# A change to a kernel

A Trainium2 kernel in raw Bass. Each change is traced through the code before it is run; then its result is given, and at the end why.

## The inputs

From the reference program:

~~~python
kernel_name = 'mk_macaron_d1_jaxref_r4_7d0880'
~~~

The reference program's inputs, by name, type and shape:

~~~text
L0_attn_x: float32 [2, 2048, 256]
L0_attn_norm1_scale: float32 [256]
L0_attn_norm2_scale: float32 [256]
L0_attn_Wq: float32 [256, 256]
L0_attn_bq: float32 [256]
L0_attn_Wk: float32 [256, 256]
L0_attn_bk: float32 [256]
L0_attn_Wv: float32 [256, 256]
L0_attn_bv: float32 [256]
L0_attn_Wg: float32 [256, 256]
L0_attn_bg: float32 [256]
L0_attn_Wo: float32 [256, 256]
L0_attn_bo: float32 [256]
L0_attn_router_W: float32 [256, 8]
L0_attn_router_b: float32 [8]
L0_attn_W1: float32 [8, 256, 1024]
L0_attn_b1: float32 [8, 1024]
L0_attn_W2: float32 [8, 1024, 256]
L0_attn_b2: float32 [8, 256]
L0_ffn_gate_w: float32 [16, 256]
L0_ffn_up_w: float32 [16, 1024, 256]
L0_ffn_up_b: float32 [16, 1024]
L0_ffn_gw: float32 [16, 1024, 256]
L0_ffn_gb: float32 [16, 1024]
L0_ffn_down_w: float32 [16, 256, 1024]
L0_ffn_down_b: float32 [16, 256]
L0_ffn_sh_gate_w: float32 [512, 256]
L0_ffn_sh_up_w: float32 [512, 256]
L0_ffn_sh_down_w: float32 [256, 512]
~~~

## The kernel

This version passes the check below. Parts that the changes do not touch are left out, as marked.

~~~python
from contextlib import ExitStack
import numpy as np
import concourse.bass as bass
from concourse import mybir
P = 128
ALU = mybir.AluOpType
ACT = mybir.ActivationFunctionType
AX = mybir.AxisListType
# ... lines 9 to 14 stand in the diff
BATCH, SEQ, D = 2, 2048, 256
N = BATCH * SEQ
T = N // P
K = D // P
EPS = 1e-5
FFN_E, FFN_F, FFN_CAP, SHARED_F = 16, 1024, N // 16 * 2, 512
MOE_E, MOE_F, MOE_CAP = 8, 1024, int(1.25 * (8 * 1024 / 8))
HEADS, DK, CHUNK = 16, 16, 64
HALF = P // DK
# ... lines 24 to 30 stand in the diff
C_RESET = C_SLOTHI + 16
C_ROW = C_RESET + T
C_MASK = C_ROW + 1
C_ALL = C_MASK + P + HALF
class Scope(ExitStack):
# ... lines 36 to 39 left out
    def sb(self, name, shape, dt=F32):
        return self.enter_context(self.nc.sbuf_tensor(f"{self.tag}_{name}", shape, dt))
    def ps(self, name, shape=(P, 512), dt=F32):
        return self.enter_context(self.nc.psum_tensor(f"{self.tag}_{name}", list(shape), dt))
    def sem(self, name):
        self.sems.append(self.nc.alloc_semaphore(name=f"{self.tag}_{name}"))
        return self.sems[-1]
# ... lines 47 to 50 left out
class Chain:
    def __init__(self, eng, sem):
        self.eng, self.sem, self.base, self.n = eng, sem, 0, 0
    def at(self, base):
        self.base, self.n = base, 0
    def step(self, ins, apart=False):
        ins.then_inc(self.sem, 1)
        self.n += 1
        if apart:
            wait_apart(self.eng, self.sem, self.base + self.n)
        else:
            self.eng.wait_ge(self.sem, self.base + self.n)
def wait_apart(eng, sem, value):
    eng.wait_ge(sem, value)
    eng.nop(nofuse=True)
# ... lines 66 to 76 left out
        for lag, step in stages:
# ... lines 78 to 87 left out
def norm_and_score(nc, tag, x_in, gate_w, consts, h_rows, x_all, ht_hi, ht_lo, logits, w_dram, w_hi, w_lo):
    E = gate_w.shape[2]
    with Scope(nc, tag) as s:
        ident = s.sb("ident", [P, P])
        gate = s.sb("gate", [P, K, E])
# ... lines 93 to 98 left out
        PIECE = raw.shape[1] // G
# ... lines 100 to 103 left out
        const_in, x_in_s = s.sem("const_in"), [s.sem(f"x_in{b}") for b in range(2)]
# ... lines 105 to 109 left out
        dve_own, pool_own, half_done = s.sem("dve_own"), s.sem("pool_own"), s.sem("half_done")
        block = s.enter_context(nc.Block())
        def group(arr, q, u):
            return arr[:, ds((q * 2 + u) * GT, GT), :]
        def tile(arr, q, u, t):
            return arr[:, ds((q * 2 + u) * GT + t, 1), :].rearrange("p t d -> p (t d)")
# ... lines 116 to 122 stand in the diff
            sp.dma_start(gate[:], gate_w).then_inc(const_in, 16)
            def load(q, u):
                sp.wait_ge(stat_done, q * 2 + (u + 1))
                sp.dma_start(group(x_all, q, u), rows_of(x_in, q, u)).then_inc(x_in_s[u], 16)
            def store(q, u):
                sp.wait_ge(h_done, q * 2 + (u + 3))
                sp.dma_start(rows_of(h_rows, q, u), h[:, u]).then_inc(h_out[u], 16)
            pipelined(sp, G, [(0, load), (1, store)])
            for u in range(2):
                sp.wait_ge(h_out[u], 16 * (G // 2) + 16)
        @block.gpsimd
        def _(pool):
            pool.memset(neg_half[:], -0.5).then_inc(half_done, 1)
            pool.wait_ge(half_done, 1)
            def root(q, u):
                g = q * 2 + u
                wait_apart(pool, stat_done, g + 3)
                wait_apart(pool, h_done, g + 1)
                pool.tensor_scalar(var_eps[:, u], mv[:, u, :, 1], EPS, None, ALU.add).then_inc(pool_own, 1)
                pool.wait_ge(pool_own, g + 1)
                pool.tensor_tensor(rstd[:, u], var_eps[:, u], neg_half[:], ALU.pow).then_inc(rstd_done, 1)
            def weights_low_part(q, u):
                wait_apart(pool, w_hi_done, 1)
                at = ds((q * 2 + u) * PIECE, PIECE)
                pool.tensor_tensor(w_lo[:].rearrange("p f w -> p (f w)")[:, at], raw[:, at],
                                   as_f32(w_hi[:].rearrange("p f w -> p (f w)")[:, at]), ALU.subtract
                                   ).then_inc(w_lo_done, 1)
            pipelined(pool, G, [(0, root), (3, weights_low_part)])
            pool.wait_ge(w_lo_done, G)
        @block.tensor
        def _(pe):
            pe.wait_ge(const_in, 32)
            def turn(q, u):
                g = q * 2 + u
                pe.wait_ge(h_done, g + 3)
                pe.wait_ge(hi_done, g + 1)
                for k in range(K):
                    for t in range(GT):
                        ins = pe.transpose(turned[u][:, k, t * P:(t + 1) * P], h[:, u, t, k * P:(k + 1) * P], ident[:])
                ins.then_inc(turn_done, 1)
            def score(q, u):
                g = q * 2 + u
                pe.wait_ge(ht_done, g + 1)
                pe.wait_ge(logit_done, g + 1)
                for t in range(GT):
                    for k in range(K):
                        ins = pe.matmul(scored[u][:, t, :], ht[:, u, k, t * P:(t + 1) * P], gate[:, k, :],
                                        start=(k == 0), stop=(k == K - 1))
                ins.then_inc(score_done, 1)
            pipelined(pe, G, [(1, turn), (2, score)])
        @block.scalar
        def _(act):
            act.dma_start(raw[:].rearrange("p (f w) -> p f w", f=w_hi.shape[1]),
                          w_dram.rearrange("f p w -> p f w")).then_inc(w_in, 16)
            act.wait_ge(w_in, 16)
            act.copy(w_hi[:].rearrange("p f w -> p (f w)"), raw[:]).then_inc(w_hi_done, 1)
            def copy_turned(q, u):
                g = q * 2 + u
                act.wait_ge(turn_done, g + 3)
                act.wait_ge(score_done, g + 1)
                act.wait_ge(lo_done, g + 1)
                for k in range(K):
                    ins = act.copy(ht[:, u, k, :], turned[u][:, k, :])
                ins.then_inc(ht_done, 1)
                for k in range(K):
                    ins = act.copy(ht_hi[:, k, columns(q, u)], turned[u][:, k, :])
                ins.then_inc(hi_done, 1)
            pipelined(act, G, [(1, copy_turned)])
        @block.vector
        def _(dve):
# ... lines 193 to 231 left out
def shared_and_search(nc, tag, w_hi, w_lo, x_all, ht_hi, ht_lo, logits, low, high, acc_out):
    E = FFN_E
    F_T = SHARED_F // P
    with Scope(nc, tag) as s:
        ones = s.sb("ones", [P, P], BF16)
        at_least = s.sb("at_least", [P, E, T], BF16)
        twice = s.sb("twice", [P, E, T])
        part = s.sb("part", [P, E])
# ... lines 240 to 259 left out
        dve_own = s.sem("dve_own")
        block = s.enter_context(nc.Block())
# ... lines 262 to 268 left out
        def _(sp):
            with sp.Fori(0, G // 2) as i:
                for b in range(2):
                    g = i * 2 + b
                    sp.wait_ge(out_done, g + 2)
                    sp.dma_start(acc_out[ds(g * (GT * P), GT * P), :].rearrange("(t p) d -> p t d", p=P),
                                 out[:, b]).then_inc(out_stored[b], 16)
            for b in range(2):
                sp.wait_ge(out_stored[b], 16 * (G // 2) + 16)
        @block.gpsimd
        def _(pool):
            pool.wait_ge(ends_done, 1)
            pool.partition_all_reduce(ends_all[:].rearrange("p a e -> p (a e)"),
                                      ends[:].rearrange("p a e -> p (a e)"), P,
                                      bass.bass_isa.ReduceOp.max).then_inc(ends_all_done, 1)
            def low_part(n, f):
                pool.wait_ge(act_hi_done, n + 1)
                pool.tensor_tensor(act_lo[:, f % 2], act_f[:, f % 2], as_f32(act_hi[:, f % 2]),
                                   ALU.subtract).then_inc(act_done, 1)
            with pool.Fori(0, G) as g:
                for f in range(F_T):
                    low_part(g * F_T + f, f)
        @block.tensor
        def _(pe):
            pe.wait_ge(ones_done, 1)
            def down(g, n, f):
# ... lines 295 to 297 left out
                for t in range(GT):
                    last = product(pe, ps_down[:, t, :],
# ... lines 300 to 303 left out
            def into(g, f):
                pe.wait_ge(act_done, g * F_T + (f + 1))
                for j, ps in enumerate((ps_gate, ps_up)):
                    for k in range(K):
                        w0 = (j * K + k) * P
                        last = product(pe, ps[f % 2][:], [w[:, f, w0:w0 + P] for w in (w_hi, w_lo)],
# ... lines 310 to 329 left out
        def _(act):
            with act.Fori(0, G // 2) as i:
                for b in range(2):
                    for f in range(F_T):
                        n = (i * 2 + b) * F_T + f
                        act.wait_ge(gu_done, n + 1)
                        act.wait_ge(act_done, n + 1)
                        act.activation(silu[:, f % 2], ps_gate[f % 2][:], ACT.Silu).then_inc(silu_done, 1)
        @block.vector
        def _(dve):
# ... lines 340 to 345 left out
            dve.memset(ones[:], 1.0).then_inc(ones_done, 1)
# ... lines 347 to 349 left out
            dve.tensor_scalar(ends[:, 1], ends[:, 1], -1.0, None, ALU.mult).then_inc(ends_done, 1)
# ... lines 351 to 356 left out
            def compare():
# ... lines 358 to 361 left out
                dve.tensor_copy(part_b[:], part[:]).then_inc(part_done, 1)
# ... lines 363 to 381 left out
            def one(g, b, last):
# ... lines 383 to 392 left out
                for t in range(0, GT, 2):
                    ins = dve.scalar_tensor_tensor(out[:, b, t:t + 2], ps_down[:, t:t + 2, :], 0.5,
                                                   x_all[:, ds(g * GT + t, 2), :], ALU.mult, ALU.add)
                ins.then_inc(out_done, 1)
                if not last:
# ... lines 398 to 407 stand in the diff
    else:
        best, best_i = largest
# ... lines 410 to 477 stand in the diff
            for r in range(ROUNDS):
                flat = sel_b[:, r].rearrange("p e t -> p (e t)")
                pe.wait_ge(sel_done, r + 1)
# ... lines 481 to 507 stand in the diff
                dve.wait_ge(prefix_done, r + 1)
                own.step(dve.tensor_copy(part[:], ps_total[r][:]))
                own.step(dve.tensor_tensor_scan(summed[:].rearrange("p e t -> p (e t)"),
                                                reset[:].rearrange("p e t -> p (e t)"),
                                                part[:].rearrange("p e t -> p (e t)"), 0.0, ALU.mult, ALU.add))
                own.step(dve.tensor_tensor(before[:], summed[:], part[:], ALU.subtract))
                own.step(dve.tensor_tensor(before[:], ps_before[r][:], before[:], ALU.add))
            if expert_chooses:
                own.step(dve.tensor_tensor(sel[:], logits[:], high[:].unsqueeze(2).to_broadcast(by_expert), ALU.is_ge))
                ask(0, sel)
# ... lines 518 to 523 stand in the diff
                left = counts[:].unsqueeze(2).to_broadcast(by_expert)
                own.step(dve.tensor_tensor(part[:], tie_pos[:], left, ALU.is_lt))
                own.step(dve.tensor_tensor(tie[:], tie[:], part[:], ALU.mult))
                own.step(dve.tensor_tensor(sel[:], sel[:], tie[:], ALU.add))
                own.step(dve.tensor_tensor(part[:], tie_pos[:], left, ALU.min))
                own.step(dve.tensor_tensor(pos[:], pos[:], part[:], ALU.add))
# ... lines 530 to 535 stand in the diff
                                               best_f[:, c, :].unsqueeze(1).to_broadcast(by_expert), ALU.is_equal))
                own.step(dve.tensor_tensor(sel[:], gate[:], tie[:], ALU.add))
                ask(0, sel)
                dve.wait_ge(gate_ready, 1)
                own.step(dve.tensor_scalar(share[:, 1], ratio[:], 1.0, None, ALU.add))
                own.step(dve.reciprocal(share[:, 0], share[:, 1]))
                own.step(dve.tensor_tensor(share[:, 1], share[:, 0], ratio[:], ALU.mult))
# ... lines 543 to 594 stand in the diff
    S = F_T * C
    IN = (2 if gated else 1)
    W = IN * K * P + D
    NI = NT // 2
    NMISC = 2 if gated else 1
    ITEM_AT = {4: 0, 6: 1} if gated else {13: 0, 15: 1, 17: 2, 19: 3, 21: 4}
# ... lines 601 to 603 left out
    A_RING = 4
    assert len(ITEM_AT) == NI and S % A_RING == 0 and F_T % RAW_RING == 0 and NI % NMISC == 0
    with Scope(nc, tag) as s:
        ident = s.sb("ident", [P, P])
        raw = s.sb("raw", [P, RAW_RING, W])
# ... lines 609 to 615 stand in the diff
        act_f = s.sb("act_f", [P, 2, 512])
        act_hi, act_lo = s.sb("act_hi", [P, A_RING, 512], F32R), s.sb("act_lo", [P, A_RING, 512], F32R)
        out = s.sb("out", [P, 2, NT, D])
        gcol = s.sb("gcol", [P, 2, NT])
# ... lines 620 to 623 left out
        const_in = s.sem("const_in")
# ... lines 625 to 627 left out
        rows_in, turned, xt_done = s.sem("rows_in"), s.sem("turned"), s.sem("xt_done")
        in_done, silu_done, act_done, down_done = (s.sem(n) for n in ("in_done", "silu_done", "act_done", "down_done"))
        read_out, out_done, scattered = s.sem("read_out"), s.sem("out_done"), s.sem("scattered")
        landed, gates_set = s.sem("landed"), s.sem("gates_set")
        dve_own, pool_own = s.sem("dve_own"), s.sem("pool_own")
        block = s.enter_context(nc.Block())
# ... lines 634 to 641 left out
        def _(sp):
            sp.dma_start(ident[:], consts[:, C_IDENT:C_IDENT + P]).then_inc(const_in, 16)
            def one(e, b, left):
                sp.wait_ge(out_done, e + 1)
                sp.dma_start(bias[:, b], bias_dram[ds(e, 1)].rearrange("e p c -> (e p) c")).then_inc(bias_in[b], 16)
                sp.dma_start(db[:, b], down_bias[ds(e, 1)].to_broadcast([P, D])).then_inc(bias_in[b], 16)
                for f in range(F_T):
                    sp.wait_ge(raw_hi, e * F_T + (f + 1))
                    sp.wait_ge(raw_lo, e * F_T + (f + 1))
                    sp.dma_start(raw[:, f % RAW_RING], w_dram[ds(e * F_T + f, 1)].rearrange("s p w -> (s p) w")
                                 ).then_inc(raw_in[f % RAW_RING], 16)
            experts(sp, one)
        @block.gpsimd
        def _(pool):
            own = Chain(pool, pool_own)
            PER = 2
            def gather(e):
                own.step(pool.tensor_copy(gid[:], gather_ids[:, ds(e, 1), :].rearrange("p e j -> p (e j)")), apart=True)
                for j in range(NT):
                    pool.indirect_dma_start(out=rows[:, j, :], out_offset=None, in_=h_rows,
# ... lines 662 to 667 stand in the diff
            gather(0)
            gather_after(0)
            def one(e, b, left):
# ... lines 671 to 679 left out
                pool.wait_ge(scattered, e * (16 * NT) + 16 * NT)
# ... lines 681 to 683 left out
        def _(pe):
            pe.wait_ge(const_in, 16)
            def turn(e, i):
                if i == 0:
                    pe.wait_ge(rows_in, e * (16 * NT) + 16 * NT)
                pe.wait_ge(xt_done, e * NI + (i + 1))
                for k in range(K):
                    for t in range(2):
                        last = pe.transpose(ps_turn[i % NMISC][:, k, t * P:(t + 1) * P],
                                            rows[:, 2 * i + t, k * P:(k + 1) * P], ident[:])
                last.then_inc(turned, 1)
            def down(e, st):
# ... lines 696 to 699 left out
                for t in range(t0, t1):
                    at = slice((t - t0) * P, (t - t0 + 1) * P)
                    last = product(pe, ps_down[:, t, :], [a[:, st % A_RING, at] for a in (act_hi, act_lo)],
                                   [w[:, f, IN * K * P:] for w in (w_hi, w_lo)],
                                   f == 0 and t % 2 == 0, f == F_T - 1)
                last.then_inc(down_done, 1)
            def into(e, st, b):
# ... lines 707 to 712 left out
                for j in range(IN):
                    for k in range(K):
                        w0 = (j * K + k) * P
                        last = product(pe, ps_in[st % 2][j][:, 0:(t1 - t0) * P],
# ... lines 717 to 719 left out
                last.then_inc(in_done, 1)
# ... lines 721 to 736 left out
        def _(act):
# ... lines 738 to 742 left out
            def hidden(e, st, b):
# ... lines 744 to 749 left out
                dst, func = (silu, ACT.Silu) if gated else (act_f, ACT.Gelu)
# ... lines 751 to 788 left out
        def _(dve):
# ... lines 790 to 798 left out
            def split_rows(e, i, b):
                dve.wait_ge(turned, e * NI + (i + 1))
                at = slice(2 * i * P, (2 * i + 2) * P)
                own.step(dve.tensor_copy(xt_hi[:, b, :, at], ps_turn[i % NMISC][:]))
                dve.tensor_tensor(xt_lo[:, b, :, at], ps_turn[i % NMISC][:], as_f32(xt_hi[:, b, :, at]),
                                  ALU.subtract).then_inc(xt_done, 1)
            def low_part(e, f):
                n = e * F_T + f
                dve.wait_ge(raw_hi, n + (RAW0 + 1))
                dve.tensor_tensor(w_lo[:, f], raw[:, f % RAW_RING], as_f32(w_hi[:, f]), ALU.subtract).then_inc(raw_lo, 1)
# ... lines 809 to 815 left out
            def activate(e, st, b):
# ... lines 817 to 824 left out
                if gated:
                    own.step(dve.scalar_tensor_tensor(act_n, ps_in[st % 2][1][:, 0:n],
                                                      bias[:, b, F_T + f:F_T + f + 1], silu[:, st % 2, 0:n],
                                                      ALU.add, ALU.mult))
# ... lines 829 to 835 stand in the diff
                dve.wait_ge(read_out, e * C + (c + 1 + READ0))
                for j in range(*CH[c]):
                    ins = dve.scalar_tensor_tensor(out[:, b, j, :], db[:, b], gcol[:, b, j:j + 1], out[:, b, j, :],
                                                   ALU.mult, ALU.add)
                if st == S - 1:
                    ins.then_inc(out_done, 1)
# ... lines 842 to 847 stand in the diff
                activate(0, st, 0)
                next_slice(0, st, 1)
            first = own.n
# ... lines 851 to 863 stand in the diff
                        activate(e + 1, st, 1 - b)
                        next_slice(e + 1, st, left - 1)
                    if S - LAG + st >= S - C:
                        add_bias(e, S - LAG + st, b)
# ... lines 868 to 880 stand in the diff
            w_hi, w_lo = (s2.sb(n, [P, SHARED_F // P, 2 * K * P + D], F32R) for n in ("w_hi", "w_lo"))
# ... lines 882 to 889 stand in the diff
    HW = P + HALF
    with Scope(nc, tag) as s:
        ident, mask = s.sb("ident", [P, P]), s.sb("mask", [P, HW])
# ... lines 893 to 916 left out
        const_in, w_hi_done, w_lo_done, set_up = (s.sem(n) for n in ("const_in", "w_hi_done", "w_lo_done", "set_up"))
# ... lines 918 to 931 left out
        block = s.enter_context(nc.Block())
        N_CONST = 8
        def row(arr, q, u):
# ... lines 935 to 938 left out
        def _(sp):
            def load(q, u):
                sp.wait_ge(a_done, q * 2 + (u + 1))
                sp.dma_start(row(x_all, q, u), rows_of(x_in, q, u)).then_inc(x_in_s[u], 16)
            def store(q, u):
                sp.wait_ge(total_done, q * 2 + (u + 1))
                sp.dma_start(rows_of(acc, q, u), row(x_all, q, u)).then_inc(stored[u], 16)
            pipelined(sp, T, [(10, store), (0, load)])
            for u in range(2):
                sp.wait_ge(stored[u], 16 * Q)
        @block.gpsimd
        def _(pool):
# ... lines 951 to 970 left out
            def rotate(q, u):
# ... lines 972 to 976 left out
                dst = rot_b[:, u].rearrange("p (h c j) -> p h c j", c=2, j=DK // 2)
# ... lines 978 to 988 left out
        def _(pe):
            pe.wait_ge(w_lo_done, K)
            pe.wait_ge(set_up, 1)
            for u in range(2):
                pe.matmul(ps_state[u][:].rearrange("p k c -> p (k c)"), zeros[:, 0:P], zeros[:], start=True, stop=False,
                          skip_group_check=True)
# ... lines 995 to 1010 left out
            def add_chunk(c, u):
                at = slice(c * CHUNK, (c + 1) * CHUNK)
# ... lines 1013 to 1029 left out
            def numerators(q, u):
# ... lines 1031 to 1034 left out
                for c in range(2):
                    at = slice(c * CHUNK, (c + 1) * CHUNK)
                    for k in range(2):
                        ins = pe.matmul(ps_num[at, k, :], qt[:, u, k, at], state[:, u, c, k, :], start=(k == 0), stop=True,
                                        skip_group_check=True)
# ... lines 1040 to 1055 left out
        def _(act):
# ... lines 1057 to 1100 left out
        def _(dve):
# ... lines 1102 to 1130 left out
            def add_bias(q, u):
# ... lines 1132 to 1138 left out
                dve.tensor_tensor(rot_a[:, u].rearrange("p (h c) -> p h c", c=DK),
                                  qk[:, u].rearrange("p (h c) -> p h c", c=DK),
                                  rope[:, ds(q, 1), 0:2, :].rearrange("p q c j -> p q (c j)")
                                  .to_broadcast([P, 2 * HEADS, DK]), ALU.mult).then_inc(rot_a_done, 1)
            def feature(q, u):
                dve.wait_ge(er_done, q * 2 + (u + 3))
                dve.wait_ge(s1_done, q * 2 + (u + 1))
                dve.scalar_tensor_tensor(phi[:, u], er[:, u], 1.0, pos_part[:, u], ALU.min, ALU.add).then_inc(phi_done, 1)
# ... lines 1147 to 1156 left out
            def divide(q, u):
# ... lines 1158 to 1170 left out
                dve.tensor_tensor(o[:, u].rearrange("p (k c) -> p k c", k=2), ps_num[:, :, 0:P],
                                  div[:].rearrange("p (k c) -> p k c", k=2), ALU.mult).then_inc(o_done, 1)
            def add_out(q, u):
# ... lines 1174 to 1176 left out
                dve.tensor_tensor(row(x2_all, q, u), ps_o[:, 1, :], row(x2_all, q, u), ALU.add).then_inc(x2_done, 1)
            pipelined(dve, T, [(10, add_out), (4, add_bias), (2, split_low), (6, state0), (7, state1), (5, feature),
                               (1, norm), (8, divide), (0, stat)])
def route(nc, tag, w, consts, x2_all, sums, h_rows, best, best_i, spare):
    with Scope(nc, tag) as s:
# ... lines 1182 to 1186 left out
        logits, top = s.sb("logits", [P, 2, 2, MOE_E]), s.sb("top", [P, 2, 2, 8])
# ... lines 1188 to 1191 left out
        const_in, mean_done, root_done, h_done, turn_done, ht_done, score_done, logit_done = (
            s.sem(n) for n in ("const_in", "mean_done", "root_done", "h_done", "turn_done", "ht_done", "score_done",
                               "logit_done"))
        h_out = [s.sem(f"h_out{b}") for b in range(2)]
        pool_own, zeros_done, spare_out = s.sem("pool_own"), s.sem("zeros_done"), s.sem("spare_out")
        best_done, index_done, kept = s.sem("best_done"), s.sem("index_done"), s.sem("kept")
        block = s.enter_context(nc.Block())
        R = T // 2
        @block.sync
        def _(sp):
            for dst, src in ((ident[:], consts[:, C_IDENT:C_IDENT + P]), (router[:], w["router"]),
                             (scale[:], w["norm2"].to_broadcast([P, D])), (rb[:], w["router_b"].to_broadcast([P, MOE_E]))):
# ... lines 1204 to 1210 stand in the diff
                sp.wait_ge(h_out[b], 16 * (R // 2) + 16)
        @block.gpsimd
        def _(pool):
            pool.memset(zeros[:], 0.0).then_inc(zeros_done, 1)
            pool.memset(neg_half[:], -0.5).then_inc(pool_own, 1)
            pool.wait_ge(pool_own, 1)
            pool.wait_ge(mean_done, 1)
            for r in range(R):
                at = slice(2 * r, 2 * r + 2)
                pool.tensor_tensor(root[:, at], root[:, at], neg_half[:, at], ALU.pow).then_inc(root_done, 1)
        @block.tensor
        def _(pe):
            pe.wait_ge(const_in, 64)
# ... lines 1224 to 1242 left out
        def _(act):
            act.wait_ge(zeros_done, 1)
            act.dma_start(spare.rearrange("(t p) d -> p t d", p=P),
                          zeros[:].unsqueeze(1).to_broadcast([P, MOE_CAP // P, D])).then_inc(spare_out, 16)
            def copy_turned(q, u):
                r = q * 2 + u
                act.wait_ge(turn_done, r + 3)
                act.wait_ge(score_done, r + 1)
                act.copy(ht[:, u], turned[u][:]).then_inc(ht_done, 1)
            pipelined(act, R, [(0, copy_turned)])
            act.wait_ge(spare_out, 16)
        @block.vector
        def _(dve):
            for sem, free in ((h_done, 2), (ht_done, 2), (logit_done, 2), (score_done, 2), (turn_done, 2), (h_out[0], 16), (h_out[1], 16)):
                dve.sem_inc(sem, free)
            dve.tensor_scalar(root[:], sums[:], 1.0 / D, None, ALU.mult).then_inc(mean_done, 1)
            dve.wait_ge(const_in, 64)
            def norm(q, u):
# ... lines 1261 to 1264 left out
                for t in range(2):
                    at = ds(r * 2 + t, 1)
# ... lines 1267 to 1269 left out
            def keep_logits(q, u):
                r = q * 2 + u
                dve.wait_ge(score_done, r + 3)
                dve.tensor_tensor(logits[:, u], scored[u][:],
                                  rb[:].unsqueeze(1).to_broadcast([P, 2, MOE_E]), ALU.add).then_inc(logit_done, 1)
            def largest(q, u):
# ... lines 1276 to 1285 left out
                dve.tensor_copy(best[:, ds(r * 2, 2), :], top[:, u])
                dve.tensor_copy(best_i[:, ds(r * 2, 2), :], top_i[:, u]).then_inc(kept, 1)
                dve.wait_ge(kept, r + 1)
            pipelined(dve, R, [(0, norm), (3, largest), (2, keep_logits)])
# ... lines 1290 to 1307 stand in the diff
    ffn_w = (w["gate_w"], w["shared_w"], w["ffn_w"], w["ffn_b"], w["ffn_db"], w["consts"])
    ffn(nc, "f1", w["x"], acc1, *ffn_w)
    attention_and_moe(nc, "m", acc1, acc2, w, w["consts"])
    ffn(nc, "f2", acc2, out, *ffn_w)
# ... lines 1312 to 1333 left out
def hidden_slices(ins, down):
    E, F = down.shape[:2]
# ... lines 1336 to 1345 left out
    o["ffn_b"] = np.ascontiguousarray(np.concatenate([by_tile(a["ffn_gb"]), by_tile(a["ffn_up_b"])], axis=2))
# ... lines 1347 to 1368 left out
~~~

## The check

Each version is built for the chip and then run in the instruction-level simulator with its race detector on. The run must end, and the outputs must be finite and agree with the reference within bounds. A version can fail by a data race, a semaphore race, a deadlock, NaN or inf, wrong values, a read of memory that it has not written, or a refusal by the build. The simulator fills memory that was never written with NaN and refuses most reads of bytes that still belong to an earlier tile.

## Change 1, to the kernel above

~~~diff
--- before.py
+++ after.py
@@ -9,6 +9,7 @@
 F32 = mybir.dt.float32
 F32R = mybir.dt.float32r
 BF16 = mybir.dt.bfloat16
+F16 = mybir.dt.float16
 I32 = mybir.dt.int32
 U32 = mybir.dt.uint32
 ds = bass.ds
@@ -24,7 +25,7 @@
 GT = 4
 G = T // GT
 W_RING = 4
-IDC = 5
+H_ROW = D + 16
 C_IDENT, C_TRI, C_IOTA = 0, P, 2 * P
 C_TILE = 3 * P
 C_SLOTHI = C_TILE + T
@@ -116,7 +117,7 @@
         def columns(q, u):
             return ds((q * 2 + u) * (GT * P), GT * P)
         def rows_of(dram, q, u):
-            return dram[columns(q, u), :].rearrange("(t p) d -> p t d", p=P)
+            return dram[columns(q, u), 0:D].rearrange("(t p) d -> p t d", p=P)
         @block.sync
         def _(sp):
             sp.dma_start(ident[:], consts[:, C_IDENT:C_IDENT + P]).then_inc(const_in, 16)
@@ -398,10 +399,13 @@
                     halve((g + 1) * F_T)
                     compare()
             groups(dve, one)
-def make_lists(nc, tag, E, NT, consts, logits, bracket, largest, gather_ids, scatter_ids, gate_cols):
-    HB = 8
-    NB = T // HB
-    HOTS = 8
+def make_lists(nc, tag, E, NT, consts, logits, bracket, largest, h_rows, gather_ids, scatter_ids):
+    EG = E // 4
+    X = EG * T
+    LANES = 32
+    R = NT * 4
+    PARTS = 2 if E > 8 else 1
+    XP = X // PARTS
     expert_chooses = bracket is not None
     if expert_chooses:
         low, high = bracket
@@ -410,68 +414,47 @@
     with Scope(nc, tag) as s:
         cst = s.sb("cst", [P, C_ALL])
         tri, ones = (s.sb(n, [P, P], BF16) for n in ("tri", "ones"))
-        lanes = s.sb("lanes", [P, P, HB], BF16)
-        reset, sel, tie, gate, summed, pos, row, tie_pos, part = (
-            s.sb(n, [P, E, T]) for n in ("reset", "sel", "tie", "gate", "summed", "pos", "row", "tie_pos", "part"))
-        sel_b, lane_b = s.sb("sel_b", [P, 2, E, T], BF16), s.sb("lane_b", [P, E, T], BF16)
-        pos_i, part_i = s.sb("pos_i", [P, E, T], I32), s.sb("part_i", [P, E, T], I32)
-        row_hot = s.sb("row_hot", [P, E, T, NT], BF16)
-        vals = s.sb("vals", [P, E, T, IDC], BF16)
-        moved = s.sb("moved", [P, E, T, NT * IDC], BF16)
-        hot = s.sb("hot", [P, HOTS, P, HB], BF16)
+        reset, sel, tie, summed, pos, tie_pos, part = (
+            s.sb(n, [P, E, T]) for n in ("reset", "sel", "tie", "summed", "pos", "tie_pos", "part"))
+        gate, shown = s.sb("gate", [P, E, T]), s.sb("shown", [P, T, E])
+        sel_b = s.sb("sel_b", [P, 2, E, T], BF16)
+        pos_i, lane_i, row_i = (s.sb(n, [P, E, T], I32) for n in ("pos_i", "lane_i", "row_i"))
+        lane, row = s.sb("lane", [P, 4, EG, T], F16), s.sb("row", [P, 4, EG, T], F16)
+        token_f, token = s.sb("token_f", [P, T]), s.sb("token", [P, T], F16)
+        row_hot = s.sb("row_hot", [P, R, 4, X], F16)
+        moved = s.sb("moved", [P, R, 4, X], F16)
+        hot = s.sb("hot", [P, 4, LANES, X], F16)
         counts = s.sb("counts", [P, E])
-        slots = s.sb("slots", [P, E, NT, IDC])
-        idf, tmp = s.sb("idf", [P, E, NT]), s.sb("tmp", [P, E, NT])
         if not expert_chooses:
+            idf, tmp = s.sb("idf", [P, E, NT]), s.sb("tmp", [P, E, NT])
             slot_no = s.sb("slot_no", [P, E, NT])
             best_f = s.sb("best_f", [P, 2, T])
             ratio, share = s.sb("ratio", [P, T]), s.sb("share", [P, 2, T])
         ROUNDS = 2 if expert_chooses else 1
         ps_before = [s.ps(f"before{r}", (P, E, T)) for r in range(ROUNDS)]
         ps_total = [s.ps(f"total{r}", (P, E, T)) for r in range(ROUNDS)]
-        PER_BANK = 512 // (NT * IDC)
-        n_banks = -(-E // PER_BANK)
-        ps_slots = [s.ps(f"slots{i}", (P, PER_BANK, NT * IDC)) for i in range(n_banks)]
+        ps_slots = s.ps("slots", (P, EG, R, 4))
         const_in, const_done = s.sem("const_in"), s.sem("const_done")
-        sel_done, prefix_done, row_done = s.sem("sel_done"), s.sem("prefix_done"), s.sem("row_done")
-        hot_done, hot_used = s.sem("hot_done"), s.sem("hot_used")
-        pool_moved, dve_moved, row_hot_done = s.sem("pool_moved"), s.sem("dve_moved"), s.sem("row_hot_done")
-        gate_asked, gate_ready, gate_made = s.sem("gate_asked"), s.sem("gate_ready"), s.sem("gate_made")
-        vals_done, dve_own, pool_own = s.sem("vals_done"), s.sem("dve_own"), s.sem("pool_own")
+        sel_done, prefix_done = s.sem("sel_done"), s.sem("prefix_done")
+        hot_done, moved_done, slots_done = s.sem("hot_done"), s.sem("moved_done"), s.sem("slots_done")
+        gate_asked, gate_ready = s.sem("gate_asked"), s.sem("gate_ready")
+        gate_shown, gate_stored = s.sem("gate_shown"), s.sem("gate_stored")
+        dve_own = s.sem("dve_own")
         block = s.enter_context(nc.Block())
         by_expert = [P, E, T]
-        def by_dve(e):
-            return NT > 4 and e % 2 == 1
-        def move(eng, e):
-            return eng.tensor_tensor(moved[:, e].rearrange("p t (j c) -> p t j c", c=IDC),
-                                     vals[:, e].unsqueeze(2).to_broadcast([P, T, NT, IDC]),
-                                     row_hot[:, e].unsqueeze(3).to_broadcast([P, T, NT, IDC]), ALU.mult)
         @block.sync
         def _(sp):
             sp.dma_start(cst[:], consts).then_inc(const_in, 16)
+            sp.wait_ge(gate_shown, 1)
+            sp.dma_start(h_rows[:, D:D + E].rearrange("(t p) e -> p t e", p=P), shown[:]).then_inc(gate_stored, 16)
+            sp.wait_ge(gate_stored, 16)
         @block.scalar
         def _(act):
             if expert_chooses:
-                act.activation(gate[:], logits[:], ACT.Sigmoid).then_inc(gate_ready, 1)
+                act.activation(shown[:].rearrange("p t e -> p e t"), logits[:], ACT.Sigmoid).then_inc(gate_shown, 1)
             else:
                 act.wait_ge(gate_asked, 1)
                 act.activation(ratio[:], ratio[:], ACT.Exp).then_inc(gate_ready, 1)
-        @block.gpsimd
-        def _(pool):
-            own = Chain(pool, pool_own)
-            pool.wait_ge(const_in, 16)
-            own.step(pool.tensor_copy(vals[:, :, :, 0], cst[:, C_TILE:C_TILE + T].unsqueeze(1).to_broadcast(by_expert)))
-            own.step(pool.tensor_copy(vals[:, :, :, 1], cst[:, C_ROW:C_ROW + 1].unsqueeze(2).to_broadcast(by_expert)))
-            pool.wait_ge(gate_ready if expert_chooses else gate_made, 1)
-            for c in range(2):
-                own.step(pool.tensor_copy(vals[:, :, :, 2 + c], gate[:]))
-                own.step(pool.tensor_tensor(gate[:], gate[:], vals[:, :, :, 2 + c], ALU.subtract))
-            pool.tensor_copy(vals[:, :, :, 4], gate[:]).then_inc(vals_done, 1)
-            pool.wait_ge(vals_done, 1)
-            pool.wait_ge(row_hot_done, 1)
-            for e in range(E):
-                if not by_dve(e):
-                    move(pool, e).then_inc(pool_moved, 1)
         @block.tensor
         def _(pe):
             pe.wait_ge(const_done, 1)
@@ -481,27 +464,26 @@
                 pe.matmul(ps_before[r][:].rearrange("p e t -> p (e t)"), tri[:], flat, start=True, stop=True)
                 pe.matmul(ps_total[r][:].rearrange("p e t -> p (e t)"), ones[:], flat,
                           start=True, stop=True).then_inc(prefix_done, 1)
-            for e in range(E):
-                made = sum(by_dve(i) == by_dve(e) for i in range(e + 1))
-                pe.wait_ge(dve_moved if by_dve(e) else pool_moved, made)
-                for n in range(NB):
-                    m = e * NB + n
-                    pe.wait_ge(hot_done, m + 1)
-                    for t in range(HB):
-                        last = pe.matmul(ps_slots[e // PER_BANK][:, e % PER_BANK, :], hot[:, m % HOTS, :, t],
-                                         moved[:, e, n * HB + t, :], start=(n == 0 and t == 0),
-                                         stop=(n == NB - 1 and t == HB - 1))
-                    last.then_inc(hot_used, 1)
+            for n in range(PARTS):
+                pe.wait_ge(moved_done, n + 1)
+                pe.wait_ge(hot_done, n + 1)
+                for x in range(n * XP, (n + 1) * XP):
+                    ins = pe.matmul(ps_slots[:, x // T], hot[:, :, :, x].rearrange("p f l -> p (f l)"),
+                                    moved[:, :, :, x], start=(x == 0), stop=(x % T == T - 1), skip_group_check=True)
+            ins.then_inc(slots_done, 1)
         @block.vector
         def _(dve):
             own = Chain(dve, dve_own)
-            dve.wait_ge(const_in, 16)
-            dve.tensor_copy(tri[:], cst[:, C_TRI:C_TRI + P])
-            dve.memset(ones[:], 1.0)
-            dve.tensor_copy(lanes[:], cst[:, C_IOTA:C_IOTA + P].unsqueeze(2).to_broadcast([P, P, HB]))
-            dve.tensor_copy(reset[:], cst[:, C_RESET:C_RESET + T].unsqueeze(1).to_broadcast(by_expert)
-                            ).then_inc(const_done, 1)
-            dve.wait_ge(const_done, 1)
+            def set_up():
+                dve.wait_ge(const_in, 16)
+                dve.tensor_copy(tri[:], cst[:, C_TRI:C_TRI + P])
+                own.step(dve.tensor_scalar(token_f[:], cst[:, C_TILE:C_TILE + T], float(P), cst[:, C_ROW:C_ROW + 1],
+                                           ALU.mult, ALU.add))
+                dve.tensor_scalar(token[:], token_f[:], -float(N // 2), None, ALU.add)
+                dve.memset(ones[:], 1.0)
+                dve.tensor_copy(reset[:], cst[:, C_RESET:C_RESET + T].unsqueeze(1).to_broadcast(by_expert)
+                                ).then_inc(const_done, 1)
+                dve.wait_ge(const_done, 1)
             def ask(r, chosen):
                 dve.tensor_copy(sel_b[:, r], chosen[:]).then_inc(sel_done, 1)
             def prefix(r, before):
@@ -518,6 +500,7 @@
                 own.step(dve.tensor_tensor(tie[:], logits[:], low[:].unsqueeze(2).to_broadcast(by_expert), ALU.is_ge))
                 own.step(dve.tensor_tensor(tie[:], tie[:], sel[:], ALU.subtract))
                 ask(1, tie)
+                set_up()
                 prefix(0, pos)
                 own.step(dve.tensor_scalar(counts[:], summed[:, :, T - 1], -1.0, float(FFN_CAP), ALU.mult, ALU.add))
                 prefix(1, tie_pos)
@@ -530,6 +513,7 @@
             else:
                 dve.tensor_tensor(ratio[:], best[:, :, 1], best[:, :, 0], ALU.subtract).then_inc(gate_asked, 1)
                 own.step(dve.tensor_copy(best_f[:], best_i[:, :, 0:2].rearrange("p t c -> p c t")))
+                set_up()
                 expert_no = cst[:, C_SLOTHI:C_SLOTHI + E].unsqueeze(2).to_broadcast(by_expert)
                 for c, hot_c in enumerate((gate, tie)):
                     own.step(dve.tensor_tensor(hot_c[:], expert_no,
@@ -543,52 +527,52 @@
                 for c, hot_c in enumerate((gate, tie)):
                     own.step(dve.tensor_tensor(hot_c[:], hot_c[:],
                                                share[:, c, :].unsqueeze(1).to_broadcast(by_expert), ALU.mult))
-                dve.tensor_tensor(gate[:], gate[:], tie[:], ALU.add).then_inc(gate_made, 1)
+                dve.tensor_tensor(shown[:].rearrange("p t e -> p e t"), gate[:], tie[:], ALU.add).then_inc(gate_shown, 1)
                 prefix(0, pos)
                 own.step(dve.scalar_tensor_tensor(sel[:], pos[:], float(MOE_CAP) - 0.5, sel[:], ALU.is_lt, ALU.mult))
                 own.step(dve.tensor_scalar(counts[:], summed[:, :, T - 1], float(MOE_CAP), None, ALU.min))
             own.step(dve.scalar_tensor_tensor(pos[:], pos[:], 1.0, sel[:], ALU.add, ALU.mult))
             own.step(dve.tensor_scalar(pos_i[:], pos[:], -1.0, None, ALU.add))
-            own.step(dve.tensor_scalar(part_i[:], pos_i[:], P.bit_length() - 1, None, ALU.arith_shift_right))
-            dve.tensor_copy(row[:], part_i[:]).then_inc(row_done, 1)
-            dve.wait_ge(row_done, 1)
-            for j in range(NT):
-                ins = dve.tensor_scalar(row_hot[:, :, :, j], row[:], float(j), None, ALU.is_equal)
-            ins.then_inc(row_hot_done, 1)
-            own.step(dve.tensor_scalar(part_i[:], pos_i[:], P - 1, None, ALU.bitwise_and))
-            own.step(dve.tensor_copy(lane_b[:], part_i[:]))
-            for e in range(E):
-                for n in range(NB):
-                    m = e * NB + n
-                    if m >= HOTS:
-                        dve.wait_ge(hot_used, m - HOTS + 1)
-                    dve.tensor_tensor(hot[:, m % HOTS], lanes[:],
-                                      lane_b[:, e, n * HB:(n + 1) * HB].unsqueeze(1).to_broadcast([P, P, HB]),
-                                      ALU.is_equal).then_inc(hot_done, 1)
-                if e + 1 < E and by_dve(e + 1):
-                    dve.wait_ge(vals_done, 1)
-                    dve.wait_ge(row_hot_done, 1)
-                    move(dve, e + 1).then_inc(dve_moved, 1)
-            dve.wait_ge(hot_used, E * NB)
-            for i in range(n_banks):
-                e0, e1 = i * PER_BANK, min(E, (i + 1) * PER_BANK)
-                last = dve.tensor_copy(slots[:, e0:e1].rearrange("p e j c -> p e (j c)"), ps_slots[i][:, 0:e1 - e0])
-            own.step(last)
-            own.step(dve.scalar_tensor_tensor(idf[:], slots[:, :, :, 0], float(P), slots[:, :, :, 1], ALU.mult, ALU.add))
-            own.step(dve.tensor_copy(gather_ids[:], idf[:]))
-            own.step(dve.tensor_tensor(tmp[:], slots[:, :, :, 2], slots[:, :, :, 3], ALU.add))
-            own.step(dve.tensor_tensor(gate_cols[:], tmp[:], slots[:, :, :, 4], ALU.add))
-            if expert_chooses:
-                own.step(dve.tensor_scalar(gate_cols[:], gate_cols[:], 0.5, None, ALU.mult))
-            else:
+            own.step(dve.tensor_scalar(lane_i[:], pos_i[:], LANES - 1, None, ALU.bitwise_and))
+            own.step(dve.tensor_scalar(row_i[:], pos_i[:], LANES.bit_length() - 1, None, ALU.arith_shift_right))
+            own.step(dve.tensor_copy(row[:].rearrange("p f g t -> p g f t"), row_i[:].rearrange("p (g f) t -> p g f t", f=4)))
+            own.step(dve.tensor_copy(lane[:].rearrange("p f g t -> p g f t"), lane_i[:].rearrange("p (g f) t -> p g f t", f=4)))
+            row_x, lane_x = (a[:].rearrange("p f g t -> p f (g t)") for a in (row, lane))
+            for n in range(PARTS):
+                at = slice(n * XP, (n + 1) * XP)
+                for r in range(R):
+                    ins = dve.tensor_scalar(row_hot[:, r, :, at], row_x[:, :, at], float(r), None, ALU.is_equal)
+                own.step(ins)
+                for g in range(n * XP // T, (n + 1) * XP // T):
+                    tx = slice(g * T, (g + 1) * T)
+                    ins = dve.tensor_tensor(moved[:, :, :, tx].rearrange("p r f t -> p (r f) t"),
+                                            row_hot[:, :, :, tx].rearrange("p r f t -> p (r f) t"),
+                                            token[:].unsqueeze(1).to_broadcast([P, R * 4, T]), ALU.mult)
+                ins.then_inc(moved_done, 1)
+                for i in range(LANES):
+                    ins = dve.tensor_scalar(hot[:, :, i, at], lane_x[:, :, at], float(i), None, ALU.is_equal)
+                ins.then_inc(hot_done, 1)
+            dve.wait_ge(slots_done, 1)
+            def place(dst):
+                out = dst[:].rearrange("p (g f) j -> p g f j", f=4)
+                slots = ps_slots[:].rearrange("p g (j q) f -> p g j q f", q=4)
+                for f in range(4):
+                    for q in range(4):
+                        ins = dve.tensor_scalar(out[q * LANES:(q + 1) * LANES, :, f, :],
+                                                slots[f * LANES:(f + 1) * LANES, :, :, q, f],
+                                                float(N // 2), None, ALU.add)
+                return ins
+            own.step(place(gather_ids))
+            if not expert_chooses:
+                own.step(place(idf))
                 slot_tiles = cst[:, C_SLOTHI:C_SLOTHI + NT].unsqueeze(1).to_broadcast([P, E, NT])
                 own.step(dve.tensor_scalar(slot_no[:], slot_tiles, float(P), cst[:, C_ROW:C_ROW + 1], ALU.mult, ALU.add))
                 own.step(dve.tensor_tensor(tmp[:], slot_no[:], counts[:].unsqueeze(2).to_broadcast([P, E, NT]), ALU.is_ge))
-                own.step(dve.scalar_tensor_tensor(tmp[:], slot_no[:], float(N), tmp[:], ALU.add, ALU.mult))
+                own.step(dve.scalar_tensor_tensor(tmp[:], slot_no[:], float(N - N // 2), tmp[:], ALU.add, ALU.mult))
                 own.step(dve.tensor_tensor(idf[:], idf[:], tmp[:], ALU.add))
-            own.step(dve.tensor_copy(scatter_ids[:], idf[:]))
+                own.step(dve.tensor_copy(scatter_ids[:], idf[:]))
 def run_experts(nc, tag, E, NT, gated, w_dram, bias_dram, down_bias, consts, h_rows, acc,
-                gather_ids, scatter_ids, gate_cols):
+                gather_ids, scatter_ids):
     F_T = FFN_F // P
     CH = [(c, min(c + 4, NT)) for c in range(0, NT, 4)]
     C = len(CH)
@@ -609,7 +593,7 @@
         w_hi, w_lo = s.sb("w_hi", [P, F_T, W], F32R), s.sb("w_lo", [P, F_T, W], F32R)
         bias = s.sb("bias", [P, 2, IN * F_T])
         db = s.sb("db", [P, 2, D])
-        rows = s.sb("rows", [P, NT, D])
+        rows = s.sb("rows", [P, NT, H_ROW])
         xt_hi = s.sb("xt_hi", [P, 2, K, NT * P], F32R)
         xt_lo = s.sb("xt_lo", [P, 2, K, NT * P], F32R)
         silu = s.sb("silu", [P, 2, 512])
@@ -662,6 +646,7 @@
                                             in_offset=bass.IndirectOffsetOnAxis(ap=gid[:, j:j + 1], axis=0)
                                             ).then_inc(rows_in, 16)
             def gather_after(e):
+                pool.wait_ge(gates_set, e + 1)
                 pool.wait_ge(turned, e * NI + NI)
                 wait_apart(pool, rows_in, e * (16 * NT) + 16 * NT)
                 gather(e + 1)
@@ -829,7 +814,8 @@
                 own.step(dve.tensor_copy(hi_n, act_n))
                 dve.tensor_tensor(lo_n, act_n, as_f32(hi_n), ALU.subtract).then_inc(act_done, 1)
             def gates(e, b):
-                dve.tensor_copy(gcol[:, b], gate_cols[:, ds(e, 1), :].rearrange("p e j -> p (e j)")).then_inc(gates_set, 1)
+                dve.tensor_scalar(gcol[:, b], rows[:, :, ds(D + e, 1)].rearrange("p j c -> p (j c)"),
+                                  0.5 if gated else 1.0, None, ALU.mult).then_inc(gates_set, 1)
             def add_bias(e, st, b):
                 c = st % C
                 dve.wait_ge(gates_set, e + 1)
@@ -842,6 +828,8 @@
             low_part(0, 0)
             for i in range(NI):
                 split_rows(0, i, 0)
+            dve.wait_ge(rows_in, 16 * NT)
+            gates(0, 0)
             for f in range(1, AHEAD):
                 low_part(0, f)
             for st in range(LAG):
@@ -851,13 +839,14 @@
             PER = NI + S * (2 if gated else 1)
             def one(e, b, left):
                 own.at(e * PER + first)
-                gates(e, b)
                 for st in range(LAG, S):
                     activate(e, st, b)
                     if st - LAG >= S - C:
                         add_bias(e, st - LAG, b)
                     if st in ITEM_AT and left:
                         split_rows(e + 1, ITEM_AT[st], 1 - b)
+                        if ITEM_AT[st] == 0:
+                            gates(e + 1, 1 - b)
                     next_slice(e, st, left)
                 for st in range(LAG):
                     if left:
@@ -868,13 +857,11 @@
             experts(dve, one)
 def ffn(nc, tag, x_in, acc, gate_w, shared_w, ffn_w, ffn_b, ffn_db, consts):
     NT = FFN_CAP // P
-    h_rows = nc.dram_tensor(f"{tag}_h", (N, D), F32, kind="Internal").ap()
+    h_rows = nc.dram_tensor(f"{tag}_h", (N, H_ROW), F32, kind="Internal").ap()
     with Scope(nc, tag) as s:
         logits = s.sb("logits", [P, FFN_E, T])
         low, high = s.sb("low", [P, FFN_E]), s.sb("high", [P, FFN_E])
         ids = s.sb("ids", [P, FFN_E, NT], U32)
-        ids2 = s.sb("ids2", [P, FFN_E, NT], U32)
-        gates = s.sb("gates", [P, FFN_E, NT])
         with Scope(nc, tag) as s2:
             x_all = s2.sb("x_all", [P, T, D])
             ht_hi, ht_lo = s2.sb("ht_hi", [P, K, N], F32R), s2.sb("ht_lo", [P, K, N], F32R)
@@ -882,8 +869,8 @@
             norm_and_score(nc, tag + "n", x_in, gate_w, consts, h_rows, x_all, ht_hi, ht_lo, logits, shared_w, w_hi,
                            w_lo)
             shared_and_search(nc, tag + "s", w_hi, w_lo, x_all, ht_hi, ht_lo, logits, low, high, acc)
-        make_lists(nc, tag + "l", FFN_E, NT, consts, logits, (low, high), None, ids, ids2, gates)
-        run_experts(nc, tag + "e", FFN_E, NT, True, ffn_w, ffn_b, ffn_db, consts, h_rows, acc, ids, ids2, gates)
+        make_lists(nc, tag + "l", FFN_E, NT, consts, logits, (low, high), None, h_rows, ids, ids)
+        run_experts(nc, tag + "e", FFN_E, NT, True, ffn_w, ffn_b, ffn_db, consts, h_rows, acc, ids, ids)
 def attention(nc, tag, x_in, acc, w, consts, x2_all, sums):
     Q = T // BATCH
     QK, VG = slice(0, 2 * D), slice(2 * D, 4 * D)
@@ -1204,7 +1191,7 @@
                 sp.dma_start(dst, src).then_inc(const_in, 16)
             def store(q, u):
                 sp.wait_ge(h_done, q * 2 + (u + 3))
-                sp.dma_start(h_rows[ds((q * 2 + u) * (2 * P), 2 * P), :].rearrange("(t p) d -> p t d", p=P), h[:, u]
+                sp.dma_start(h_rows[ds((q * 2 + u) * (2 * P), 2 * P), 0:D].rearrange("(t p) d -> p t d", p=P), h[:, u]
                              ).then_inc(h_out[u], 16)
             pipelined(sp, R, [(0, store)])
             for b in range(2):
@@ -1290,18 +1277,17 @@
             dve.wait_ge(logit_done, R + 2)
 def attention_and_moe(nc, tag, x_in, acc, w, consts):
     NT = MOE_CAP // P
-    h_rows = nc.dram_tensor(f"{tag}_h", (N, D), F32, kind="Internal").ap()
+    h_rows = nc.dram_tensor(f"{tag}_h", (N, H_ROW), F32, kind="Internal").ap()
     with Scope(nc, tag) as s:
         best, best_i = s.sb("best", [P, T, 8]), s.sb("best_i", [P, T, 8], U32)
         ids, ids2 = s.sb("ids", [P, MOE_E, NT], U32), s.sb("ids2", [P, MOE_E, NT], U32)
-        gates = s.sb("gates", [P, MOE_E, NT])
         with Scope(nc, tag) as s2:
             x2_all, sums = s2.sb("x2_all", [P, T, D]), s2.sb("sums", [P, T])
             attention(nc, tag + "a", x_in, acc, w, consts, x2_all, sums)
             route(nc, tag + "r", w, consts, x2_all, sums, h_rows, best, best_i, acc[N:N + MOE_CAP])
-        make_lists(nc, tag + "l", MOE_E, NT, consts, None, None, (best, best_i), ids, ids2, gates)
+        make_lists(nc, tag + "l", MOE_E, NT, consts, None, None, (best, best_i), h_rows, ids, ids2)
         run_experts(nc, tag + "e", MOE_E, NT, False, w["moe_w"], w["moe_b"], w["moe_db"], consts, h_rows, acc,
-                    ids, ids2, gates)
+                    ids, ids2)
 def macaron(nc, w, out):
     acc1 = nc.dram_tensor("after_ffn1", (N, D), F32, kind="Internal").ap()
     acc2 = nc.dram_tensor("after_moe", (N + MOE_CAP, D), F32, kind="Internal").ap()
~~~

### Trace

1. Hunks in order.
 - `F16` is added. `IDC` goes and `H_ROW = D + 16` = 272 arrives.
 - `rows_of` takes columns `0:D`.
 - `make_lists` is rebuilt: new `lane`, `row`, `token`, `row_hot`, `moved`, `hot`, `shown`, one `ps_slots`, and semaphores `moved_done`, `slots_done`, `gate_shown`, `gate_stored`. Its Pool block is removed. SP stores `shown` to `h_rows[:, D:D + E]`.
 - DVE constants move into `set_up()`. The list tail becomes `place`.
 - `run_experts`: `rows` is `[P, NT, H_ROW]`, Pool waits on `gates_set`, and `gates` reads `rows` and is called earlier.
 - `ffn` and `attention_and_moe`: `h_rows` is `(N, H_ROW)`, `gates` is gone, and FFN passes `ids` twice.
 - The store in `route` takes `0:D`.

2. Sizes. T=32.
 - FFN: E=16, NT=512/128=4, EG=4, X=128, R=16, PARTS=2, XP=64. MoE: E=8, MOE_CAP=1280, NT=10, EG=2, X=64, R=40, PARTS=1, XP=64.
 - `ps_slots` holds 4·16·4=256 fp32, or 2·40·4=320 fp32, so it fits one 512-word bank. With two or four full banks for before/total, at most five banks are used.
 - `hot` is 32768 or 16384 B; `row_hot` and `moved` are 16384 or 20480 B each. The large x_all and ht scope is closed before these, so space is ample.

3. Slot arithmetic.
 - Slot 0: lane 0, row 0. Slot 37: lane 5, row 1. Slot 511: lane 31, row 15. Slot 1279: row 39 = R-1. The shift is `LANES.bit_length() - 1` = 5.
 - An unchosen token has `pos_i` = -1, giving lane 31 and row -1, which no `float(r)` equals, so it adds nothing.
 - `place` reads row j·4+q at PSUM partitions f·32+l and writes partitions q·32+l, column j. That is slot j·128+q·32+l, and expert g·4+f matches the `(g f)` split. Starts are multiples of 32. Each has one PSUM input and an SBUF output, legal for VectorE.

4. Is fp16 exact enough? `token` is tile·128+row-2048, from -2048 to 2047, and integers to 2048 are exact in fp16. Hot values are 0 or 1 and sums are fp32. `place` adds 2048 back. An empty MoE slot yields 2048, a valid gather row. Its scatter id is 2048+(slot+2048)=N+slot, the spare area. Indices are right.

5. Accumulation. Only x=0 has `start`. At x=32, group g=1 writes columns whose bits the first matmul cleared. The Trainium skill's PSUM page says a start matmul clears the whole bank over the quadrants written and that a later one overwrites where the bit is clear, provided columns are disjoint. `ps_slots[:, x // T]` gives disjoint columns, and M=128 covers all four quadrants. Sums are correct.

6. PE against DVE. For n=0 PE waits `moved_done` 1 and `hot_done` 1; for n=1 it waits 2 and 2. DVE then writes `at` = 64..127 while PE reads x = 0..63. In `hot[:, :, i, at]` and `moved` these are different bytes. `own.step(ins)` orders `row_hot` before the multiply. `slots_done` follows x=127 (or 63), and matmuls complete in order. No overlap remains.

7. `set_up` order. FFN runs ask(0), ask(1), set_up, prefix. PE first waits `const_done`, which DVE raises without waiting on PE. `token_f` is waited on before `token`, and `const_done` is waited on before `reset` or `token` is read. In the MoE branch `expert_no` reads `cst` after `set_up`, which waits `const_in`. No cycle and no early read.

8. The removed Pool block held waits on `gate_ready`, `gate_made`, `row_hot_done` and `vals_done`, serving buffers that are gone. `shown` is written by ACT (FFN) or DVE (MoE) and raises `gate_shown`. SP waits for 1, stores, and waits `gate_stored` 16 before ending its block. The data has landed by then.

9. `gates` in `run_experts`.
 - First trip: DVE waits `rows_in` 16·NT, then raises `gates_set` to 1. Pool's gather(1) waits for that, so rows are not overwritten early.
 - Middle trip: `gates(e + 1)` follows `split_rows(e + 1, 0)`, whose `turned` wait comes from PE after its `rows_in` wait for e+1. gather(e+2) needs `gates_set` e+2.
 - Last trip: `left` false skips both.
 - Is `gcol[:, 1 - b]` still read for e-1? Every add_bias(e-1) ends in trip e-1, each after its `read_out` wait. The printed part is ordered; ACT's own reads are left out.
 - Deadlock? `gates(e + 1)` needs only rows e+1, already gathered. No.

10. Who writes all bytes that the gather reads? `pool.indirect_dma_start(out=rows[:, j, :], out_offset=None, in_=h_rows,` now moves 272 columns per row.
 - FFN: `rows_of` writes 0..255, and `h_rows[:, D:D + E]` with E=16 writes 256..271. All 272 are written.
 - MoE: `route` stores `0:D`, and `make_lists` with E=8 stores 256..263. Columns 264..271 remain.
 - The MoE tensor is separate, `f"{tag}_h"` with tag "m", kind "Internal", so FFN's stores do not reach it. `make_lists` and `run_experts` receive it next, with no further writer in the printed lines; `attention` does not receive it.
 - Every gathered MoE row thus reads 8 words (32 B) never written, filled with NaN, and copies them to `rows[:, j, 264:272]`.

11. Is the NaN consumed? PE transposes read `k * P:(k + 1) * P`, up to column 255. `gates` reads D+e with e ≤ 7, up to 263. So outputs would stay finite, and on the chip these bytes are harmless. The check however counts a read of unwritten memory as a failure by itself, and this DMA makes that read on every schedule, at gather(0) of the MoE.

12. Other places. `rows[:, :, ds(D + e, 1)]` merges a trailing size-1 dimension at stride 272, a plain strided operand. `rows` grows by 640 B in MoE, while 320 B of `gates` go. The factor 0.5 for FFN and 1.0 for MoE matches the earlier scaling.

13. Weighing. Index arithmetic, accumulation and ordering hold. The one certain defect is the MoE gather of columns 264..271, which have no writer. The forecast is a read of never-written memory at the first MoE gather. The remaining doubt is that those bytes are only copied and never computed on, so a simulator lenient towards plain copies would let the version pass.

Verdict before the run: it reads memory that it has not written, or goes out of bounds (chance of passing: 37 in 100).

### Result

The version produced NaN or inf.

~~~text
NonfiniteError: m_h has 1024 nan elements, 2.941176470588235% of the runs that the gather moves
~~~

## Trying a fix

Step 10 found this fault. In the message, `m_h` is the MoE `h_rows`; 1024 is 128 gathered rows times the 8 unwritten columns 264..271, and 2.941 percent is 8/272. The width `H_ROW` suits only the 16 experts of the FFN, so each call needs `D + E` columns.

~~~diff
--- before.py
+++ after.py
@@ -594,5 +594,5 @@
         bias = s.sb("bias", [P, 2, IN * F_T])
         db = s.sb("db", [P, 2, D])
-        rows = s.sb("rows", [P, NT, H_ROW])
+        rows = s.sb("rows", [P, NT, h_rows.shape[1]])
         xt_hi = s.sb("xt_hi", [P, 2, K, NT * P], F32R)
         xt_lo = s.sb("xt_lo", [P, 2, K, NT * P], F32R)
@@ -1278,5 +1278,5 @@
 def attention_and_moe(nc, tag, x_in, acc, w, consts):
     NT = MOE_CAP // P
-    h_rows = nc.dram_tensor(f"{tag}_h", (N, H_ROW), F32, kind="Internal").ap()
+    h_rows = nc.dram_tensor(f"{tag}_h", (N, D + MOE_E), F32, kind="Internal").ap()
     with Scope(nc, tag) as s:
         best, best_i = s.sb("best", [P, T, 8]), s.sb("best_i", [P, T, 8], U32)
~~~

The MoE rows become 264 columns: `route` writes 0..255 and `make_lists` writes 256..263, so the gather moves no unwritten word. `gates` reads at most column 263. The FFN keeps 272 columns, all written, and `rows` shrinks by 320 B per partition in the MoE. The remaining risk is a later fault in the MoE expert loop or its scatter that the stop at the gather hid; the waits traced there hold, so passing is likely. Chance of passing: 88 in 100.

The patched version passed the check.

The pass confirms the cause: with `D + MOE_E` columns every gathered MoE word has a writer, and the expert loop and scatter behind the first stop also pass. The patch cures the fault, adds no wait and gives up nothing of the change. The FFN tensor still takes its width from `H_ROW = D + 16`; `D + FFN_E` there would tie it to the expert count. The patched version was not run on a chip.

## Why change 1 failed

The rule that decides the case is the check's: a gather may move only words that have been written, even where nothing computes on them. It comes from the message, which counts the non-finite words in what the gather moves.

A chip would likely not be harmed (not run): by the code the extra words are copied and never used. Before change 1 the tensor was `(N, D)`, filled completely by the store in `route`, which protected the same gather.

The trace in hindsight. The forecast named the right fault; the check reported it as NaN in what the gather moves, not as a read of unwritten memory. Step 10 decided it by listing the writers for each expert count. The result settles the doubt left in step 13: a plain indirect copy of unwritten words is enough to stop the run. Step 9 left ACT's reads aside as not printed; the patched version keeps that ordering unchanged and passed. Two side remarks were loose and change nothing in the forecast. Step 2 speaks of full banks, but in the MoE `before` and `total` hold 8·32 = 256 fp32 each, half a bank. Step 8 says that the removed waits served buffers that are gone. `vals` is gone, but `gate`, `row_hot` and `moved` remain, reshaped in part, and Pool no longer touches them. The chance of 37 was too high for a defect that step 13 called certain.

To carry over. When data is packed into spare columns of a row that is gathered whole, and one width constant serves callers with different counts, add up for each caller which columns are written and compare the sum with the row width the gather moves.
